# Gated cross-attention followed by a gated top-two mixture-of-experts layer

A Trainium2 kernel in raw Bass, and a series of changes to it. Each change is traced through the code, then its result is given.

Pool, ACT, DVE and PE run `each_step` over eight groups of four sequences as a software pipeline: the `LAG_*` constants delay attention, routing and sending by whole steps, and the helpers `group` and `sequence` return `None` outside the valid range. Routing picks two experts per token. ACT and DVE assemble rows in `xr`, DVE computes row numbers in `posi`, and Pool scatters the rows to `rows` in HBM. A plan then divides the rows into 72 slots; SP loads slots through the ring `xg`, the expert network runs under `each_slot`, and Pool scatters the results from `yo` to `picked`. Finally SP loads `picked` into `yb`, DVE adds both picks to `xs`, and ACT stores `xs`. All order between engines and DMAs comes from explicit semaphores with counted waits.

## The inputs

The reference program's inputs, by name, type and shape:

~~~text
x: float32 [32, 128, 128]
ctx_2048: float32 [32, 128, 256]
mask_BxS2_fk1: float32 [32, 128]
g_xattn: float32 [1]
g_ffn: float32 [1]
L0_xattn_W_src: float32 [256, 256]
L0_xattn_b_src: float32 [256]
L0_xattn_W_tgt: float32 [128, 128]
L0_xattn_b_tgt: float32 [128]
L0_xattn_W_out: float32 [128, 256]
L0_xattn_b_out: float32 [128]
L0_ffn_router_w: float32 [8, 128]
L0_ffn_w1: float32 [8, 128, 512]
L0_ffn_w2: float32 [8, 512, 128]
~~~

## The kernel

This version passes the check below. Parts that the changes do not touch are left out, as marked.

~~~python
from contextlib import ExitStack
import concourse.bass as bass
from concourse import mybir
F32 = mybir.dt.float32
BF16 = mybir.dt.bfloat16
U32 = mybir.dt.uint32
I32 = mybir.dt.int32
F32R = mybir.dt.float32r
ALU = mybir.AluOpType
ACT = mybir.ActivationFunctionType
AX = mybir.AxisListType
BATCH = 32
T = 128
D = 128
SRC = 256
FCH = SRC // 128
HEADS = 8
HD = D // HEADS
HALF = HEADS // 2
VPAD = 32
EXPERTS = 8
HID = 512
HCH = HID // 128
GROUP = 4
GROUPS = BATCH // GROUP
EPS = 1e-5
SCALE = float(HD) ** -0.5
MASKED = 1e30
LAG_PROJ = 4
LAG_SCORE = 6
LAG_PV = 7
LAG_O = 8
LAG_OUT = 3
LAG_ROUTE = 4
LAG_SEND = 5
STEADY = LAG_SEND
DRAINED = GROUPS + LAG_SEND + 1
ROW = D + 2
CAP = BATCH * T
REGION = CAP + 128
PICKS = 2 * BATCH * T
RING = 8
XRING = 4
LAG_UP = 2
LAG_HT = 3
LAG_DOWN = 4
SLOTS = -(-(PICKS // 128 + EXPERTS - 1) // RING) * RING
SPARE = SLOTS - PICKS // 128
NOWHERE = 1 << 20
W1_STEPS = range(GROUP, GROUP + EXPERTS)
def each_step(eng, body):
    for g in range(STEADY):
        for k in range(GROUP):
            body(g, k)
    with eng.Fori(STEADY, GROUPS) as g:
        for k in range(GROUP):
            body(g, k)
    for g in range(GROUPS, DRAINED):
        for k in range(GROUP):
            body(g, k)
def sequence(g, k, lag):
    n = GROUP * g + (k - lag)
    if isinstance(n, int) and not 0 <= n < BATCH:
        return None
    return n
def group(g, lag):
    n = g - lag
    if isinstance(n, int) and not 0 <= n < GROUPS:
        return None
    return n
def each_slot(eng, body):
    for r in range(RING):
        body(0, r)
    with eng.Fori(1, SLOTS // RING) as q:
        for r in range(RING):
            body(q, r)
    for r in range(LAG_DOWN):
        body(SLOTS // RING, r)
def slot_of(q, r, lag):
    j = RING * q + (r - lag)
    if isinstance(j, int) and not 0 <= j < SLOTS:
        return None
    return j
def wait(eng, sem, value):
    if not isinstance(value, int) or value > 0:
        eng.wait_ge(sem, value)
def gated_cross_attention_moe(nc, x, ctxT, mask, weights, vectors, w1, w2, ident_c, tables_c,
                              integers_c, rows, picked, out):
    with ExitStack() as stack:
        def sb(name, shape, dt=F32):
            return stack.enter_context(nc.sbuf_tensor(name, shape, dt))
        def bank(name, cols=512):
            return stack.enter_context(nc.psum_tensor(name, [128, cols], F32))
        def sem(name):
            return stack.enter_context(nc.semaphore(name))
# ... lines 96 to 169 left out
        tinv = sb("tinv", [128, GROUP])
        tw = sb("tw", [128, GROUP])
        sel = sb("sel", [128, 2, GROUP, EXPERTS])
        sel_b = sb("sel_b", [128, GROUP, EXPERTS], BF16)
        before = sb("before", [128, EXPERTS], BF16)
        picks = sb("picks", [128, EXPERTS])
        place = sb("place", [128, GROUP, EXPERTS])
        placed = sb("placed", [128, 2, GROUP, EXPERTS])
        pos = sb("pos", [128, 2, GROUP])
        posi = sb("posi", [128, 2, GROUP], I32)
        xr = sb("xr", [128, 2, GROUP, ROW])
        total = sb("total", [128, EXPERTS])
        more = sb("more", [128, EXPERTS, BATCH])
        nslots = sb("nslots", [128, EXPERTS])
        upto = sb("upto", [128, EXPERTS, EXPERTS])
        ends = sb("ends", [128, EXPERTS])
        past = sb("past", [128, SLOTS, EXPERTS])
        gone = sb("gone", [128, SLOTS, EXPERTS])
        sexp = sb("sexp", [128, SLOTS])
        sgone = sb("sgone", [128, SLOTS])
        srow = sb("srow", [128, SLOTS])
        slot_row = sb("slot_row", [128, SLOTS], I32)
        slot_exp = sb("slot_exp", [128, SLOTS], I32)
        prow = sb("prow", [128, EXPERTS])
        pad_row = sb("pad_row", [128, EXPERTS], I32)
        w1h = sb("w1h", [128, EXPERTS, HID], F32R)
        w1l = sb("w1l", [128, EXPERTS, HID], F32R)
        xg = sb("xg", [128, RING, ROW])
        xh = sb("xh", [128, XRING, 128], F32R)
        xl = sb("xl", [128, XRING, 128], F32R)
        yo = sb("yo", [128, RING, D])
        hid = probT[:, :, 0:HCH, :]
        hidT = probT[:, :, HCH:2 * HCH, :]
        yb = prob[:, :, :, :].rearrange("p r (b k) d -> p r b k d", k=2)
        ps_score = [bank("ps_score0"), bank("ps_score1")]
        ps_pT = [bank("ps_pT0"), bank("ps_pT1")]
        ps_xT = bank("ps_xT")
        ps_proj = bank("ps_proj")
        ps_o = bank("ps_o")
        ps_tail = bank("ps_tail")
        ps_y = [ps_proj, ps_o]
        ps_x = [ps_xT, ps_tail]
        s_ident = sem("s_ident")
# ... lines 213 to 222 left out
        s_gate = sem("s_gate")
        s_setup = sem("s_setup")
        s_pad0 = sem("s_pad0")
        s_pen = sem("s_pen")
        s_late = sem("s_late")
        s_st1 = sem("s_st1")
        s_nm1 = sem("s_nm1")
        s_ln1 = sem("s_ln1")
        s_rs1 = sem("s_rs1")
        s_xn = sem("s_xn")
        s_xb = sem("s_xb")
        s_xT = sem("s_xT")
        s_xnT = sem("s_xnT")
        s_proj = sem("s_proj")
        s_k = sem("s_k")
        s_q = sem("s_q")
        s_v = sem("s_v")
        s_xo = sem("s_xo")
        s_kb = sem("s_kb")
# ... lines 242 to 260 left out
        s_x2n = sem("s_x2n")
        s_x2Tp = sem("s_x2Tp")
        s_x2nT = sem("s_x2nT")
        s_xr = sem("s_xr")
        s_lg = sem("s_lg")
        s_rt = sem("s_rt")
        s_lexp = sem("s_lexp")
        s_rank = sem("s_rank")
        s_pos = sem("s_pos")
        s_send = sem("s_send")
        s_pads = sem("s_pads")
        s_total = sem("s_total")
        s_plan = sem("s_plan")
        s_w1h = sem("s_w1h")
        s_w1l = sem("s_w1l")
        f_load = [sem(f"f_load{i}") for i in range(RING)]
        f_xT = sem("f_xT")
        f_xh = sem("f_xh")
        f_xl = sem("f_xl")
        f_up = sem("f_up")
        f_gelu = sem("f_gelu")
        f_hT = sem("f_hT")
        f_hTs = sem("f_hTs")
        f_down = sem("f_down")
        f_y = sem("f_y")
        f_send = [sem(f"f_send{i}") for i in range(RING)]
        f_settled = sem("f_settled")
        s_yb = [sem(f"s_yb{i}") for i in range(2)]
        s_y1 = sem("s_y1")
        s_y2 = sem("s_y2")
        s_out = sem("s_out")
        ROUTE = 23
        STATS = 2 * GROUP
        POS = 5
        SEND = 16 * 2 * GROUP
        PLAN = 16
        PAD_ROWS = 3
        x_v = x.rearrange("b t d -> t b d")
        out_v = out.rearrange("b t d -> t b d")
        picked_v = picked.rearrange("(b t k) d -> t b k d", t=T, k=2)
        mask_v = mask.rearrange("b t -> (b t)").unsqueeze(0)
        GT = GROUP * T
        def flat(ap):
            return ap.rearrange("p a b -> p (a b)")
        def heads(ap):
            return ap.rearrange("p (h s) -> p h s", h=HALF)
        def seqs(ap):
            return ap.rearrange("p (b s) -> p b s", b=GROUP)
        block = stack.enter_context(nc.Block())
        @block.sync
        def _(sp):
            def row_of(at, highest):
                return nc.values_load(
                    at, engines=[mybir.EngineType.SP], min_val=0, max_val=highest,
                    skip_runtime_bounds_check_because="no expert has more than CAP rows, and no "
                    "slot past an expert's last one starts behind SPARE slots of zeros")
            sp.dma_start(xs[:, 0:GROUP, :], x_v[:, 0:GROUP, :]).then_inc(s_x, 16)
            sp.dma_start(ident[:, :], ident_c).then_inc(s_ident, 16)
            sp.dma_start(wts[:, :], weights).then_inc(s_wts, 16)
            sp.dma_start(vecs[:, :], vectors.broadcast_to([128, 2 * D + 2])).then_inc(s_wts, 16)
            for b in range(2):
                sp.dma_start(ctxs[:, b, :, :], ctxT[:, b, :, :]).then_inc(s_ctx[b], 16)
            sp.dma_start(maskbc[:, 0:GT], mask_v[:, 0:GT].broadcast_to([128, GT])).then_inc(s_mask0, 16)
            sp.dma_start(tables[:, :], tables_c).then_inc(s_tables, 16)
            sp.dma_start(maskrow[:, :], mask_v).then_inc(s_tables, 16)
            for b in range(2, GROUP):
                sp.dma_start(ctxs[:, b, :, :], ctxT[:, b, :, :]).then_inc(s_ctx[b], 16)
            sp.dma_start(maskbc[:, GT:BATCH * T], mask_v[:, GT:BATCH * T]
                         .broadcast_to([128, BATCH * T - GT])).then_inc(s_mask, 16)
            sp.dma_start(integers[:, :], integers_c).then_inc(s_ints, 16)
            sp.dma_start(w1s[:, :, :], w1.rearrange("e d h -> d e h")).then_inc(s_ffnw, 16)
            with sp.Fori(1, GROUPS) as g:
                sp.wait_ge(s_x, 16 * g)
                sp.dma_start(xs[:, bass.ds(GROUP * g, GROUP), :],
                             x_v[:, bass.ds(GROUP * g, GROUP), :]).then_inc(s_x, 16)
                for b in range(GROUP):
                    sp.wait_ge(s_proj, GROUP * g + (b - GROUP + 1))
                    sp.dma_start(ctxs[:, b, :, :],
                                 ctxT[:, bass.ds(GROUP * g + b, 1), :, :]
                                 .rearrange("p o c t -> p (o c) t")).then_inc(s_ctx[b], 16)
            for e in range(EXPERTS):
                sp.dma_start(w2s[:, e, :, :], w2[e, :, :].rearrange("(c p) d -> p c d", p=128)
                             ).then_inc(s_ffnw, 16)
            sp.wait_ge(s_pad0, 2)
            sp.dma_start(rows[EXPERTS * REGION:EXPERTS * REGION + 128 * SPARE, :]
                         .rearrange("(i p) c -> p i c", p=128),
                         padrow[:, :].unsqueeze(1).broadcast_to([128, SPARE, ROW])).then_inc(s_pads, 16)
            sp.wait_ge(s_plan, PAD_ROWS)
            for e in range(EXPERTS):
                r = row_of(pad_row[0:1, e:e + 1], EXPERTS * REGION - 128)
                sp.dma_start(rows[bass.ds(r, 128), :], padrow[:, :]).then_inc(s_pads, 16)
            sp.wait_ge(s_plan, PLAN)
            sp.wait_ge(s_pads, 16 * (1 + EXPERTS))
            sp.wait_ge(s_send, SEND * GROUPS)
            def load(j, r, first):
                at = row_of(slot_row[0:1, j:j + 1] if isinstance(j, int)
                            else slot_row[0:1, bass.ds(j, 1)], (EXPERTS + 1) * REGION - 128)
                if not first:
                    sp.wait_ge(f_send[r], 2 * (j - r))
                sp.dma_start(xg[:, r, :], rows[bass.ds(at, 128), :]).then_inc(f_load[r], 16)
            for r in range(RING):
                load(r, r, True)
            with sp.Fori(1, SLOTS // RING) as q:
                for r in range(RING):
                    load(RING * q + r, r, False)
            for r in range(RING):
                sp.wait_ge(f_send[r], 16 * (SLOTS // RING))
            for j in range(2):
                sp.dma_start(yb[:, j, :, :, :], picked_v[:, GROUP * j:GROUP * (j + 1), :, :]
                             ).then_inc(s_yb[j], 16)
            with sp.Fori(1, GROUPS // 2) as q:
                for j in range(2):
                    G = 2 * q + j
                    sp.wait_ge(s_y2, G - 1)
                    sp.dma_start(yb[:, j, :, :, :], picked_v[:, bass.ds(GROUP * G, GROUP), :, :]
                                 ).then_inc(s_yb[j], 16)
            sp.wait_ge(s_out, 16 * GROUPS)
        @block.gpsimd
        def _(pool):
            nc.gpsimd.memset(minus_half[:, :], -0.5).then_inc(s_zero, 1)
            nc.gpsimd.memset(onesrow[:, :], 0.0).then_inc(s_zero, 1)
            nc.gpsimd.memset(vals[:, :, :, :], 0.0).then_inc(s_zero, 1)
            nc.gpsimd.memset(penalty[:, :], 0.0).then_inc(s_zero, 1)
            pool.wait_ge(s_zero, 4)
            nc.gpsimd.memset(onesrow[0:1, :], 1.0).then_inc(s_pool0, 1)
            nc.gpsimd.memset(vals[:, :, :, HD:HD + 1], 1.0).then_inc(s_pool0, 1)
            def step(g, k):
                G = group(g, 0)
                if k == 1 and G is not None:
                    pool.wait_ge(s_ln1, G + 1)
                    wait(pool, s_xn, GROUP * G)
                    nc.gpsimd.tensor_tensor(rs1[:, :], ve1[:, :], minus_half[:, :],
                                            ALU.pow).then_inc(s_rs1, 1)
                if isinstance(g, int) and (g, k) == (0, 2):
                    pool.wait_ge(s_tables, 32)
                    nc.gpsimd.tensor_scalar(penalty[0:1, :], maskrow[:, :], -1.0, MASKED,
                                            ALU.add, ALU.mult).then_inc(s_pen, 1)
                G = group(g, LAG_OUT)
                if k == 2 and G is not None:
                    pool.wait_ge(s_ln2, G + 1)
                    wait(pool, s_x2n, GROUP * G)
                    nc.gpsimd.tensor_tensor(rs2[:, :], ve2[:, :], minus_half[:, :],
                                            ALU.pow).then_inc(s_rs2, 1)
                G = group(g, LAG_SEND)
                if k in (0, 1) and G is not None:
                    pool.wait_ge(s_pos, POS * G + 4)
                    pool.wait_ge(s_rt, ROUTE * G + ROUTE)
                    pool.wait_ge(s_xr, 2 * G + 2)
                    settled()
                    for b in range(GROUP):
                        nc.gpsimd.indirect_dma_start(
                            out=rows, out_offset=bass.IndirectOffsetOnAxis(ap=posi[:, k, b:b + 1], axis=0),
                            in_=xr[:, k, b, :], in_offset=None).then_inc(s_send, 16)
                n = sequence(g, k, LAG_PROJ)
                if n is not None:
                    r = (k - LAG_PROJ) % 2
                    pool.wait_ge(s_k, n + 1)
                    wait(pool, s_sc, 2 * (n - 1))
                    nc.gpsimd.tensor_tensor(
                        kblk[:, r, :, :], kT[:, r, :].unsqueeze(1).broadcast_to([128, HEADS, T]),
                        headmask.unsqueeze(2).broadcast_to([128, HEADS, T]),
                        ALU.mult).then_inc(s_kb, 1)
                G = group(g, 0)
                if k == 3 and G is not None:
                    if isinstance(g, int) and g == 0:
                        pool.wait_ge(s_setup, 2)
                    pool.wait_ge(s_xn, GROUP * G + GROUP)
                    nc.gpsimd.tensor_tensor(
                        xs[:, bass.ds(GROUP * G, GROUP), :], xs[:, bass.ds(GROUP * G, GROUP), :],
                        bout_g[:, :].unsqueeze(1).broadcast_to([128, GROUP, D]),
                        ALU.add).then_inc(s_xb, 1)
            bound = pool.to_reg(PICKS - 1)
            carriers = []
            def settled():
                carriers.append(None)
                c = len(carriers) % 32
                return nc.gpsimd.tensor_tensor(pscratch[0:1, c:c + 1], minus_half[0:1, 0:1],
                                               minus_half[0:1, 0:1], ALU.add)
            each_step(pool, step)
            def send(j, r):
                pool.wait_ge(f_y, j + 1)
                wait(pool, f_settled, j)
                settled().then_inc(f_settled, 1)
                nc.gpsimd.indirect_dma_start(
                    out=picked, out_offset=bass.IndirectOffsetOnAxis(
                        ap=xg[:, r, D + 1:D + 2].bitcast(I32), axis=0),
                    in_=yo[:, r, :], in_offset=None, bounds_check=bound,
                    oob_is_err=False).then_inc(f_send[r], 16)
            for r in range(RING):
                send(r, r)
            with pool.Fori(1, SLOTS // RING) as q:
                for r in range(RING):
                    send(RING * q + r, r)
        @block.scalar
        def _(act):
            act.wait_ge(s_wts, 32)
            nc.scalar.activation(tgates[:, :], gates[:, :], ACT.Tanh).then_inc(s_gate, 1)
            def step(g, k):
                G = group(g, LAG_ROUTE)
                if k == 2 and G is not None:
                    wait(act, s_send, SEND * G)
                    for i in range(2):
                        nc.scalar.activation(xr[:, i, :, 0:D], x2n[:, :, :], ACT.Copy).then_inc(s_xr, 1)
                n = sequence(g, k, LAG_PROJ)
                if n is not None:
                    act.wait_ge(s_xT, n + 1)
                    wait(act, s_proj, n - 1)
                    nc.scalar.activation(xnT[:, (k - LAG_PROJ) % 2, :], ps_xT[:, 0:T],
                                         ACT.Copy).then_inc(s_xnT, 1)
                G = group(g, LAG_OUT)
                if k == 0 and G is not None:
                    act.wait_ge(s_onTp, G + 1)
                    wait(act, s_oproj, G)
                    nc.scalar.activation(flat(onT[:, :, :]), ps_tail[:, :], ACT.Copy).then_inc(s_onT, 1)
                if k == 3 and G is not None:
                    act.wait_ge(s_x2Tp, G + 1)
                    wait(act, s_lg, G)
                    nc.scalar.activation(flat(x2nT[:, :, :]), ps_tail[:, :],
                                         ACT.Copy).then_inc(s_x2nT, 1)
                n = sequence(g, k, LAG_PV)
                if n is not None:
                    r = (k - LAG_PV) % 2
                    wait(act, s_pv, n - 1)
                    for h in range(2):
                        act.wait_ge(s_pT, 2 * n + (h + 1))
                        nc.scalar.activation(flat(probT[:, r, HALF * h:HALF * (h + 1), :]),
                                             ps_pT[h][:, :], ACT.Copy).then_inc(s_pTs, 1)
                n = sequence(g, k, LAG_SCORE)
                if n is not None:
                    r = (k - LAG_SCORE) % 2
                    for h in range(2):
                        act.wait_ge(s_cen, 2 * n + (h + 1))
                        p = flat(prob[:, r, HALF * h:HALF * (h + 1), :])
                        nc.scalar.activation(p, p, ACT.Exp, scale=SCALE).then_inc(s_exp, 1)
                G = group(g, LAG_ROUTE)
                if k == 2 and G is not None:
                    act.wait_ge(s_rt, ROUTE * G + 2)
                    nc.scalar.activation(flat(lexp[:, :, :]), flat(lcen[:, :, :]),
                                         ACT.Exp).then_inc(s_lexp, 1)
                if isinstance(g, int) and GROUP * g + k in W1_STEPS:
                    e = GROUP * g + k - W1_STEPS[0]
                    act.wait_ge(s_ffnw, 16)
                    nc.scalar.activation(w1h[:, e, :], w1s[:, e, :], ACT.Copy).then_inc(s_w1h, 1)
                n = sequence(g, k, LAG_PV)
                if n is not None:
                    act.wait_ge(s_pv, n + 1)
                    wait(act, s_o, n)
                    nc.scalar.activation(flat(oT[:, :, :]), ps_o[:, 0:2 * T], ACT.Copy).then_inc(s_oT, 1)
            each_step(act, step)
            def work(q, r):
                j = slot_of(q, r, 0)
                if j is not None:
                    act.wait_ge(f_xT, j + 1)
                    wait(act, f_up, j - XRING + 1)
                    nc.scalar.activation(xh[:, r % XRING, :], ps_x[r % 2][:, 0:128],
                                         ACT.Copy).then_inc(f_xh, 1)
                j = slot_of(q, r, LAG_UP)
                if j is not None:
                    i = (r - LAG_UP) % 2
                    act.wait_ge(f_up, j + 1)
                    wait(act, f_hT, j - 1)
                    nc.scalar.activation(hid[:, i, :, :], heads(ps_score[i][:, :]),
                                         ACT.Gelu).then_inc(f_gelu, 1)
            each_slot(act, work)
            for G in range(GROUPS):
                act.wait_ge(s_y2, G + 1)
                act.dma_start(out_v[:, GROUP * G:GROUP * (G + 1), :],
                              xs[:, GROUP * G:GROUP * (G + 1), :]).then_inc(s_out, 16)
        @block.vector
        def _(dve):
            carriers = []
            def settled():
                carriers.append(None)
                c = len(carriers) % 32
                nc.vector.memset(scratch[:, c:c + 1], 0.0)
            def statistics(G, s, st, mv, ve, nm, done, used):
                wait(dve, used, GROUP * G)
                settled()
                for b in range(GROUP):
# ... lines 540 to 546 left out
                nc.vector.tensor_scalar(nm[:, :], mv[:, :, 0], -1.0, None, ALU.mult).then_inc(done[0], 1)
                nc.vector.tensor_scalar(ve[:, :], mv[:, :, 1], EPS, None, ALU.add).then_inc(done[1], 1)
            def early_setup():
                dve.wait_ge(s_gate, 1)
                nc.vector.tensor_scalar(flat(wout_g[:, :, :]), wout, tgates[:, 0:1], None,
                                        ALU.mult).then_inc(s_setup, 1)
                nc.vector.tensor_scalar(bout_g[:, :], bout, tgates[:, 0:1], None,
                                        ALU.mult).then_inc(s_setup, 1)
            def late_setup():
                nc.vector.memset(padrow[:, 0:D], 0.0).then_inc(s_pad0, 1)
                nc.vector.memset(before[:, :], 0.0).then_inc(s_late, 1)
                nc.vector.memset(ones_b[:, :], 1.0).then_inc(s_late, 1)
                nc.vector.memset(rsum[:, :, :], 1.0).then_inc(s_late, 1)
                dve.wait_ge(s_tables, 32)
                dve.wait_ge(s_ints, 16)
                nc.vector.tensor_copy(padrow[:, D:ROW].bitcast(I32), padmeta).then_inc(s_pad0, 1)
                nc.vector.tensor_copy(strict_b[:, :], strict).then_inc(s_late, 1)
                nc.vector.tensor_scalar(regions[:, :], iota8, float(REGION), None, ALU.mult).then_inc(s_late, 1)
                dve.wait_ge(s_late, 5)
                settled()
            def normalise(G, seqs_of, dst, nm, rs, done):
                for b in seqs_of:
                    nc.vector.tensor_scalar(
                        dst[:, b, :], xs[:, bass.ds(GROUP * G + b, 1), :].rearrange("p o d -> p (o d)"),
                        nm[:, b:b + 1], rs[:, b:b + 1], ALU.add, ALU.mult).then_inc(done, 1)
            def route(G):
                at = [0]
                def then(ins):
                    at[0] += 1
                    ins.then_inc(s_rt, 1)
                def done(back=0):
                    dve.wait_ge(s_rt, ROUTE * G + (at[0] - back))
                logits = seqs(ps_tail[:, :])[:, :, 0:EXPERTS]
                def per_expert(ap):
                    return ap.unsqueeze(2).broadcast_to([128, GROUP, EXPERTS])
                dve.wait_ge(s_lg, G + 1)
# ... lines 583 to 606 left out
                experts = iota8.unsqueeze(1).broadcast_to([128, GROUP, EXPERTS])
                wait(dve, s_pos, POS * G)
                for i in range(2):
                    then(nc.vector.tensor_tensor(sel[:, i, :, :], experts, per_expert(topf[:, :, i]),
                                                 ALU.is_equal))
                then(nc.vector.reciprocal(tinv[:, :], tsum[:, :]))
                done()
                then(nc.vector.tensor_tensor(sel_b[:, :, :], sel[:, 0, :, :], sel[:, 1, :, :], ALU.add))
                then(nc.vector.tensor_scalar(tw[:, :], tinv[:, :], tgates[:, 1:2], None, ALU.mult))
                done()
                then(nc.vector.tensor_reduce(picks[:, :], sel_b[:, :, :].rearrange("p b e -> p e b"),
                                             AX.X, ALU.add))
                wait(dve, s_send, SEND * G)
                then(nc.vector.tensor_tensor(
                    xr[:, :, :, D].rearrange("p k b -> p b k"), top[:, :, 0:2],
                    tw[:, :].unsqueeze(2).broadcast_to([128, GROUP, 2]), ALU.mult))
                then(nc.vector.tensor_copy(
                    xr[:, :, :, D + 1].bitcast(I32),
                    dest[:, bass.ds(GROUP * G, GROUP), :].rearrange("p b k -> p k b")))
                done()
                assert at[0] == ROUTE
            def position(G):
                dve.wait_ge(s_rank, G + 1)
                wait(dve, s_send, SEND * G)
                nc.vector.tensor_tensor(
                    place[:, :, :], ps_tail[:, 0:GROUP * EXPERTS].rearrange("p (b e) -> p b e", b=GROUP),
                    regions[:, :].unsqueeze(1).broadcast_to([128, GROUP, EXPERTS]),
                    ALU.add).then_inc(s_pos, 1)
                dve.wait_ge(s_pos, POS * G + 1)
                nc.vector.tensor_tensor(
                    placed[:, :, :, :], sel[:, :, :, :],
                    place[:, :, :].unsqueeze(1).broadcast_to([128, 2, GROUP, EXPERTS]),
                    ALU.mult).then_inc(s_pos, 1)
                dve.wait_ge(s_pos, POS * G + 2)
                nc.vector.tensor_reduce(pos[:, :, :], placed[:, :, :, :], AX.X, ALU.add).then_inc(s_pos, 1)
                dve.wait_ge(s_pos, POS * G + 3)
                nc.vector.tensor_copy(posi[:, :, :], pos[:, :, :]).then_inc(s_pos, 1)
                nc.vector.tensor_tensor(before[:, :], before[:, :], picks[:, :], ALU.add).then_inc(s_pos, 1)
                dve.wait_ge(s_pos, POS * G + POS)
            def plan():
                at = [0]
                def then(ins):
                    at[0] += 1
                    ins.then_inc(s_plan, 1)
                    dve.wait_ge(s_plan, at[0])
                dve.wait_ge(s_total, 1)
                then(nc.vector.tensor_copy(total[:, :], ps_tail[:, 0:EXPERTS]))
                then(nc.vector.tensor_tensor(prow[:, :], total[:, :], regions[:, :], ALU.add))
                then(nc.vector.tensor_copy(pad_row[:, :], prow[:, :]))
                then(nc.vector.tensor_scalar(srow[:, 0:BATCH], iota[:, 0:BATCH], 128.0, None, ALU.mult))
                then(nc.vector.tensor_tensor(
                    more[:, :, :], total[:, :].unsqueeze(2).broadcast_to([128, EXPERTS, BATCH]),
                    srow[:, 0:BATCH].unsqueeze(1).broadcast_to([128, EXPERTS, BATCH]), ALU.is_gt))
                then(nc.vector.tensor_reduce(nslots[:, :], more[:, :, :], AX.X, ALU.add))
                then(nc.vector.tensor_tensor(
                    upto[:, :, :], below,
                    nslots[:, :].unsqueeze(1).broadcast_to([128, EXPERTS, EXPERTS]), ALU.mult))
                then(nc.vector.tensor_reduce(ends[:, :], upto[:, :, :], AX.X, ALU.add))
                then(nc.vector.tensor_tensor(
                    past[:, :, :], iota[:, 0:SLOTS].unsqueeze(2).broadcast_to([128, SLOTS, EXPERTS]),
                    ends[:, :].unsqueeze(1).broadcast_to([128, SLOTS, EXPERTS]), ALU.is_ge))
                then(nc.vector.tensor_tensor(
                    gone[:, :, :], past[:, :, :],
                    nslots[:, :].unsqueeze(1).broadcast_to([128, SLOTS, EXPERTS]), ALU.mult))
                then(nc.vector.tensor_reduce(sexp[:, :], past[:, :, :], AX.X, ALU.add))
                then(nc.vector.tensor_reduce(sgone[:, :], gone[:, :, :], AX.X, ALU.add))
                then(nc.vector.tensor_tensor(srow[:, :], iota[:, 0:SLOTS], sgone[:, :], ALU.subtract))
                then(nc.vector.tensor_scalar(sgone[:, :], srow[:, :], 128.0, None, ALU.mult))
                then(nc.vector.scalar_tensor_tensor(slot_row[:, :], sexp[:, :], float(REGION),
                                                    sgone[:, :], ALU.mult, ALU.add))
                then(nc.vector.tensor_scalar(slot_exp[:, :], sexp[:, :], float(EXPERTS - 1), None,
                                             ALU.min))
                assert at[0] == PLAN
            def step(g, k):
                G = group(g, LAG_SEND)
                if k == 0 and G is not None:
                    position(G)
                G = group(g, LAG_OUT)
                if k == 2 and G is not None:
                    dve.wait_ge(s_rs2, G + 1)
                    dve.wait_ge(s_nm2, G + 1)
                    wait(dve, s_x2Tp, G)
                    wait(dve, s_xr, 2 * G)
                    normalise(G, range(GROUP), x2n, nm2, rs2, s_x2n)
                G = group(g, 0)
# ... lines 692 to 726 left out
                if n is not None:
                    r = (k - LAG_PROJ) % 2
                    cols = bass.ds(n * T, T)
                    if isinstance(n, int) and n in (0, GROUP):
                        dve.wait_ge(s_mask0 if n == 0 else s_mask, 16)
                    dve.wait_ge(s_proj, n + 1)
                    wait(dve, s_kb, n - 1)
                    nc.vector.scalar_tensor_tensor(kT[:, r, :], ps_proj[:, 0:T], bkey,
                                                   maskbc[:, cols], ALU.add, ALU.mult).then_inc(s_k, 1)
                    wait(dve, s_sc, 2 * (n - 1))
                    nc.vector.scalar_tensor_tensor(qT[:, r, :], ps_proj[:, T:2 * T], bqry,
                                                   maskbc[:, cols], ALU.add, ALU.mult).then_inc(s_q, 1)
                    wait(dve, s_pv, n - 3)
                    nc.vector.tensor_tensor(
                        vals[:, (k - LAG_PROJ) % 4, :, 0:HD],
                        ps_proj[:, 2 * T:3 * T].rearrange("p (h c) -> p h c", c=HD),
                        bval.rearrange("p (h c) -> p h c", c=HD), ALU.add).then_inc(s_v, 1)
                    dve.wait_ge(s_xb, g)
                    x1 = xs[:, bass.ds(n, 1), :].rearrange("p o d -> p (o d)")
                    nc.vector.tensor_tensor(x1, ps_proj[:, 3 * T:4 * T], x1, ALU.add).then_inc(s_xo, 1)
                G = group(g, 0)
                if k == 0 and G is not None:
                    dve.wait_ge(s_x, 16 * (G + 1))
                    statistics(G, s_st1, st1, mv1, ve1, nm1, (s_nm1, s_ln1), s_xn)
                G = group(g, LAG_OUT)
                if k == 1 and G is not None:
                    dve.wait_ge(s_oproj, G + 1)
                    wait(dve, s_xo, GROUP * G + GROUP)
                    x4 = xs[:, bass.ds(GROUP * G, GROUP), :]
                    nc.vector.tensor_tensor(x4, seqs(ps_tail[:, :]), x4, ALU.add).then_inc(s_x2, 1)
                    dve.wait_ge(s_x2, G + 1)
                    statistics(G, s_st2, st2, mv2, ve2, nm2, (s_nm2, s_ln2), s_x2n)
                G = group(g, LAG_ROUTE)
                if k == 2 and G is not None:
                    route(G)
                G = group(g, 0)
# ... lines 763 to 789 left out
                    nc.vector.tensor_copy(hidT[:, i, :, :], heads(ps_pT[i][:, :])).then_inc(f_hTs, 1)
                j = slot_of(q, r, LAG_DOWN)
                if j is not None:
                    i = (r - LAG_DOWN) % RING
                    dve.wait_ge(f_down, j + 1)
                    wait(dve, f_send[i], 2 * (j - i))
                    nc.vector.tensor_scalar(yo[:, i, :], ps_y[i % 2][:, 0:D], xg[:, i, D:D + 1], None,
                                            ALU.mult).then_inc(f_y, 1)
            each_slot(dve, work)
            def add_picks(q):
                for j in range(2):
                    G = 2 * q + j
                    x4 = xs[:, bass.ds(GROUP * G, GROUP), :]
                    dve.wait_ge(s_yb[j], 16 * (q + 1))
                    nc.vector.tensor_tensor(x4, x4, yb[:, j, :, 0, :], ALU.add).then_inc(s_y1, 1)
                    dve.wait_ge(s_y1, G + 1)
                    nc.vector.tensor_tensor(x4, x4, yb[:, j, :, 1, :], ALU.add).then_inc(s_y2, 1)
            with dve.Fori(0, GROUPS // 2) as q:
                add_picks(q)
        @block.tensor
        def _(pe):
            pe.wait_ge(s_ident, 16)
            def step(g, k):
                n = sequence(g, k, LAG_PROJ)
                if n is not None:
                    pe.wait_ge(s_xn, n + 1)
                    wait(pe, s_xnT, n)
                    nc.tensor.transpose(ps_xT[:, 0:T], xn[:, (k - LAG_PROJ) % GROUP, :],
                                        ident[:, :]).then_inc(s_xT, 1)
                G = group(g, LAG_OUT)
# ... lines 820 to 831 left out
                G = group(g, LAG_ROUTE)
                if k == 2 and G is not None:
                    pe.wait_ge(s_x2nT, G + 1)
                    wait(pe, s_x2, min(G + 2, GROUPS) if isinstance(G, int) else G + 2)
                    wait(pe, s_pos, POS * (G - 1) + 1)
                    for b in range(GROUP):
                        last = nc.tensor.matmul(ps_tail[:, b * 128:(b + 1) * 128], x2nT[:, b, :],
# ... lines 839 to 856 left out
                G = group(g, LAG_OUT)
                if k == 0 and G is not None:
                    pe.wait_ge(s_on, GROUP * G + GROUP)
                    wait(pe, s_x2nT, G)
                    wait(pe, s_pos, POS * (G - 2) + 1)
                    for b in range(GROUP):
                        last = nc.tensor.transpose(ps_tail[:, b * T:(b + 1) * T], on[:, b, :], ident[:, :])
# ... lines 864 to 910 left out
                G = group(g, LAG_ROUTE)
                if k == 3 and G is not None:
                    pe.wait_ge(s_rt, ROUTE * G + 21)
                    if isinstance(G, int) and G == 0:
                        pe.wait_ge(s_late, 5)
                    pe.wait_ge(s_x2nT, min(G + 2, GROUPS) if isinstance(G, int) else G + 2)
                    nc.tensor.matmul(ps_tail[:, 0:GROUP * EXPERTS], strict_b[:, :], flat(sel_b[:, :, :]),
                                     start=True, stop=False)
# ... lines 919 to 927 left out
            each_step(pe, step)
            pe.wait_ge(s_pos, POS * GROUPS)
            nc.tensor.matmul(ps_tail[:, 0:EXPERTS], ones_b[:, :], before[:, :], start=True,
                             stop=True).then_inc(s_total, 1)
# ... lines 932 to 934 left out
            def experts_of(first, count):
                at = (slot_exp[0:1, first:first + count] if isinstance(first, int)
                      else slot_exp[0:1, bass.ds(first, count)])
                _, values = nc.values_load_multi_w_load_instructions(
                    at, engines=[mybir.EngineType.PE], min_val=0, max_val=EXPERTS - 1,
                    skip_runtime_bounds_check_because="the plan takes the minimum with the last expert")
                return [bass.ds(v, 1) for v in values]
# ... lines 942 to 949 left out
                def expert(lag):
                    return turn["experts"][r - lag - turn["first"]]
# ... lines 952 to 988 left out
def kernel(x, ctx_2048, mask_BxS2_fk1, g_xattn, g_ffn, L0_xattn_W_src, L0_xattn_b_src,
# ... lines 990 to 998 left out
    def chunks(a):
        return np.concatenate([a[:128], a[128:]], axis=1)
    dest = np.arange(PICKS, dtype=np.int32).reshape(BATCH, T, 2).transpose(1, 0, 2).reshape(T, -1)
    arrays = {
# ... lines 1003 to 1010 left out
        "tables_c": np.concatenate([
            np.kron(np.eye(HEADS), np.ones((HD, 1))), np.tile(np.arange(SLOTS + EXPERTS), (128, 1)),
            np.triu(np.ones((128, 128)), 1),
            np.tile(np.tril(np.ones((EXPERTS, EXPERTS))).reshape(1, -1), (128, 1))],
            axis=1).astype(np.float32),
        "integers_c": np.concatenate([dest, np.tile(np.array([0, NOWHERE], np.int32), (128, 1))], axis=1),
# ... lines 1017 to 1019 left out
    args = {k: nc.dram_tensor(k, a.shape, mybir.dt.from_np(a.dtype), kind="ExternalInput").ap()
            for k, a in arrays.items()}
    out = nc.dram_tensor("out", [BATCH, T, D], F32, kind="ExternalOutput").ap()
    rows = nc.dram_tensor("rows", [(EXPERTS + 1) * REGION, ROW], F32, kind="Internal").ap()
    picked = nc.dram_tensor("picked", [PICKS, D], F32, kind="Internal").ap()
# ... lines 1025 to 1028 left out
~~~

## The check

Each version is built for the chip and then run in the instruction-level simulator with its race detector on. The run must end, and the outputs must be finite and agree with the reference within bounds. A version can fail by a data race (a PSUM bank conflict among them), a semaphore race, a deadlock, NaN or inf, wrong values, a read of memory that it has not written, or a refusal by the build. The simulator fills memory that was never written with NaN and refuses most reads of bytes that still belong to an earlier tile.

## Change 1, to the kernel above

This one passes the check and is taken as given; a later change starts from it.

~~~diff
--- before.py
+++ after.py
@@ -34,7 +34,7 @@
 LAG_ROUTE = 4
 LAG_SEND = 5
 STEADY = LAG_SEND
-DRAINED = GROUPS + LAG_SEND + 1
+DRAINED = GROUPS + LAG_SEND
 ROW = D + 2
 CAP = BATCH * T
 REGION = CAP + 128
~~~

## Change 2, on top of change 1

~~~diff
--- before.py
+++ after.py
@@ -68,6 +68,12 @@
     if isinstance(n, int) and not 0 <= n < GROUPS:
         return None
     return n
+def outbox(G):
+    shared = GROUPS - LAG_ROUTE
+    if not isinstance(G, int) or G <= shared:
+        return 0, G
+    i = (G - shared) % 2
+    return i, (G - shared - i) // 2 + (shared if i == 0 else 0)
 def each_slot(eng, body):
     for r in range(RING):
         body(0, r)
@@ -176,8 +182,8 @@
         place = sb("place", [128, GROUP, EXPERTS])
         placed = sb("placed", [128, 2, GROUP, EXPERTS])
         pos = sb("pos", [128, 2, GROUP])
-        posi = sb("posi", [128, 2, GROUP], I32)
-        xr = sb("xr", [128, 2, GROUP, ROW])
+        posi = sb("posi", [128, 2, 2, GROUP], I32)
+        xr = sb("xr", [128, 2, 2, GROUP, ROW])
         total = sb("total", [128, EXPERTS])
         more = sb("more", [128, EXPERTS, BATCH])
         nslots = sb("nslots", [128, EXPERTS])
@@ -267,7 +273,7 @@
         s_lexp = sem("s_lexp")
         s_rank = sem("s_rank")
         s_pos = sem("s_pos")
-        s_send = sem("s_send")
+        s_send = [sem(f"s_send{i}") for i in range(2)]
         s_pads = sem("s_pads")
         s_total = sem("s_total")
         s_plan = sem("s_plan")
@@ -285,7 +291,7 @@
         f_y = sem("f_y")
         f_send = [sem(f"f_send{i}") for i in range(RING)]
         f_settled = sem("f_settled")
-        s_yb = [sem(f"s_yb{i}") for i in range(2)]
+        s_yb = [sem(f"s_yb{i}") for i in range(GROUPS)]
         s_y1 = sem("s_y1")
         s_y2 = sem("s_y2")
         s_out = sem("s_out")
@@ -351,7 +357,8 @@
                 sp.dma_start(rows[bass.ds(r, 128), :], padrow[:, :]).then_inc(s_pads, 16)
             sp.wait_ge(s_plan, PLAN)
             sp.wait_ge(s_pads, 16 * (1 + EXPERTS))
-            sp.wait_ge(s_send, SEND * GROUPS)
+            for i, used in (outbox(GROUPS - 2), outbox(GROUPS - 1)):
+                sp.wait_ge(s_send[i], SEND * (used + 1))
             def load(j, r, first):
                 at = row_of(slot_row[0:1, j:j + 1] if isinstance(j, int)
                             else slot_row[0:1, bass.ds(j, 1)], (EXPERTS + 1) * REGION - 128)
@@ -402,15 +409,18 @@
                     nc.gpsimd.tensor_tensor(rs2[:, :], ve2[:, :], minus_half[:, :],
                                             ALU.pow).then_inc(s_rs2, 1)
                 G = group(g, LAG_SEND)
-                if k in (0, 1) and G is not None:
+                pick = k if not isinstance(G, int) or G < GROUPS - LAG_ROUTE else k - 2
+                if pick in (0, 1) and G is not None:
+                    i = outbox(G)[0]
                     pool.wait_ge(s_pos, POS * G + 4)
                     pool.wait_ge(s_rt, ROUTE * G + ROUTE)
                     pool.wait_ge(s_xr, 2 * G + 2)
                     settled()
                     for b in range(GROUP):
                         nc.gpsimd.indirect_dma_start(
-                            out=rows, out_offset=bass.IndirectOffsetOnAxis(ap=posi[:, k, b:b + 1], axis=0),
-                            in_=xr[:, k, b, :], in_offset=None).then_inc(s_send, 16)
+                            out=rows, out_offset=bass.IndirectOffsetOnAxis(
+                                ap=posi[:, i, pick, b:b + 1], axis=0),
+                            in_=xr[:, i, pick, b, :], in_offset=None).then_inc(s_send[i], 16)
                 n = sequence(g, k, LAG_PROJ)
                 if n is not None:
                     r = (k - LAG_PROJ) % 2
@@ -458,9 +468,11 @@
             def step(g, k):
                 G = group(g, LAG_ROUTE)
                 if k == 2 and G is not None:
-                    wait(act, s_send, SEND * G)
+                    box, used = outbox(G)
+                    wait(act, s_send[box], SEND * used)
                     for i in range(2):
-                        nc.scalar.activation(xr[:, i, :, 0:D], x2n[:, :, :], ACT.Copy).then_inc(s_xr, 1)
+                        nc.scalar.activation(xr[:, box, i, :, 0:D], x2n[:, :, :],
+                                             ACT.Copy).then_inc(s_xr, 1)
                 n = sequence(g, k, LAG_PROJ)
                 if n is not None:
                     act.wait_ge(s_xT, n + 1)
@@ -616,18 +628,20 @@
                 done()
                 then(nc.vector.tensor_reduce(picks[:, :], sel_b[:, :, :].rearrange("p b e -> p e b"),
                                              AX.X, ALU.add))
-                wait(dve, s_send, SEND * G)
+                box, used = outbox(G)
+                wait(dve, s_send[box], SEND * used)
                 then(nc.vector.tensor_tensor(
-                    xr[:, :, :, D].rearrange("p k b -> p b k"), top[:, :, 0:2],
+                    xr[:, box, :, :, D].rearrange("p k b -> p b k"), top[:, :, 0:2],
                     tw[:, :].unsqueeze(2).broadcast_to([128, GROUP, 2]), ALU.mult))
                 then(nc.vector.tensor_copy(
-                    xr[:, :, :, D + 1].bitcast(I32),
+                    xr[:, box, :, :, D + 1].bitcast(I32),
                     dest[:, bass.ds(GROUP * G, GROUP), :].rearrange("p b k -> p k b")))
                 done()
                 assert at[0] == ROUTE
             def position(G):
                 dve.wait_ge(s_rank, G + 1)
-                wait(dve, s_send, SEND * G)
+                box, used = outbox(G)
+                wait(dve, s_send[box], SEND * used)
                 nc.vector.tensor_tensor(
                     place[:, :, :], ps_tail[:, 0:GROUP * EXPERTS].rearrange("p (b e) -> p b e", b=GROUP),
                     regions[:, :].unsqueeze(1).broadcast_to([128, GROUP, EXPERTS]),
@@ -640,7 +654,7 @@
                 dve.wait_ge(s_pos, POS * G + 2)
                 nc.vector.tensor_reduce(pos[:, :, :], placed[:, :, :, :], AX.X, ALU.add).then_inc(s_pos, 1)
                 dve.wait_ge(s_pos, POS * G + 3)
-                nc.vector.tensor_copy(posi[:, :, :], pos[:, :, :]).then_inc(s_pos, 1)
+                nc.vector.tensor_copy(posi[:, box, :, :], pos[:, :, :]).then_inc(s_pos, 1)
                 nc.vector.tensor_tensor(before[:, :], before[:, :], picks[:, :], ALU.add).then_inc(s_pos, 1)
                 dve.wait_ge(s_pos, POS * G + POS)
             def plan():
~~~

The change gives `xr`, `posi` and `s_send` two boxes chosen by `outbox`, moves later groups' sends to `k` 2 and 3, and enlarges `s_yb`. Two things are to be checked: whether each `SEND * used` wait covers exactly the earlier sends from that box before `xr` or `posi` is rewritten, and whether the moved sends leave no circular wait among `pool`, `act` and `dve`.

`outbox` gives box 0 to groups 0 to 4 and 6, with `used` 0 to 4 and 5, and box 1 to groups 5 and 7, with `used` 0 and 1. `outbox` gets a symbolic `G` only for groups up to 3, where `(0, G)` is the same answer. One group sends eight scatters of 16, so `SEND` is 128 and `SEND * used` equals the earlier sends from that box. Group G's own scatters cannot fill the count: they need its `s_xr`, `s_rt` and `s_pos`, which are raised behind those waits. SP awaits 768 and 256, all 1024.

At `g = 8`, routing group 4 needs group 3, still sent at `k` 0 and 1. At `g = 9`, group 4 goes out at `k` 2 and 3, while group 5 routes into box 1 with a count of 0, so `wait` emits nothing. At `g = 10`, group 6 needs 640, finished by the sends of `g = 9`; at `g = 11`, group 7 needs 128 from `g = 10`. Pool computes `rs2` ahead of the sends of the same step, so `normalise` on `dve` never waits behind them. No circle closes.

Verdict: it passes the check.

Result: the version passed the check.

## Change 3, on top of change 2

~~~diff
--- before.py
+++ after.py
@@ -206,7 +206,9 @@
         yo = sb("yo", [128, RING, D])
         hid = probT[:, :, 0:HCH, :]
         hidT = probT[:, :, HCH:2 * HCH, :]
-        yb = prob[:, :, :, :].rearrange("p r (b k) d -> p r b k d", k=2)
+        yb = [half.rearrange("p (g b k d) -> p g b k d", b=GROUP, k=2, d=D)[:, g]
+              for half in (w1s[:, :, :].rearrange("p e h -> p (e h)"), maskbc[:, :])
+              for g in range(GROUPS // 2)]
         ps_score = [bank("ps_score0"), bank("ps_score1")]
         ps_pT = [bank("ps_pT0"), bank("ps_pT1")]
         ps_xT = bank("ps_xT")
@@ -235,6 +237,7 @@
         s_nm1 = sem("s_nm1")
         s_ln1 = sem("s_ln1")
         s_rs1 = sem("s_rs1")
+        s_mr1 = sem("s_mr1")
         s_xn = sem("s_xn")
         s_xb = sem("s_xb")
         s_xT = sem("s_xT")
@@ -296,6 +299,7 @@
         s_y2 = sem("s_y2")
         s_out = sem("s_out")
         ROUTE = 23
+        SELECTED = 18
         STATS = 2 * GROUP
         POS = 5
         SEND = 16 * 2 * GROUP
@@ -331,6 +335,8 @@
             sp.dma_start(maskrow[:, :], mask_v).then_inc(s_tables, 16)
             for b in range(2, GROUP):
                 sp.dma_start(ctxs[:, b, :, :], ctxT[:, b, :, :]).then_inc(s_ctx[b], 16)
+            sp.wait_ge(s_x, 16)
+            sp.dma_start(xs[:, GROUP:2 * GROUP, :], x_v[:, GROUP:2 * GROUP, :]).then_inc(s_x, 16)
             sp.dma_start(maskbc[:, GT:BATCH * T], mask_v[:, GT:BATCH * T]
                          .broadcast_to([128, BATCH * T - GT])).then_inc(s_mask, 16)
             sp.dma_start(integers[:, :], integers_c).then_inc(s_ints, 16)
@@ -372,15 +378,8 @@
                     load(RING * q + r, r, False)
             for r in range(RING):
                 sp.wait_ge(f_send[r], 16 * (SLOTS // RING))
-            for j in range(2):
-                sp.dma_start(yb[:, j, :, :, :], picked_v[:, GROUP * j:GROUP * (j + 1), :, :]
-                             ).then_inc(s_yb[j], 16)
-            with sp.Fori(1, GROUPS // 2) as q:
-                for j in range(2):
-                    G = 2 * q + j
-                    sp.wait_ge(s_y2, G - 1)
-                    sp.dma_start(yb[:, j, :, :, :], picked_v[:, bass.ds(GROUP * G, GROUP), :, :]
-                                 ).then_inc(s_yb[j], 16)
+            for G in range(GROUPS):
+                sp.dma_start(yb[G], picked_v[:, GROUP * G:GROUP * (G + 1), :, :]).then_inc(s_yb[G], 16)
             sp.wait_ge(s_out, 16 * GROUPS)
         @block.gpsimd
         def _(pool):
@@ -409,7 +408,7 @@
                     nc.gpsimd.tensor_tensor(rs2[:, :], ve2[:, :], minus_half[:, :],
                                             ALU.pow).then_inc(s_rs2, 1)
                 G = group(g, LAG_SEND)
-                pick = k if not isinstance(G, int) or G < GROUPS - LAG_ROUTE else k - 2
+                pick = {1: 0, 3: 1}.get(k) if isinstance(G, int) and G == GROUPS - 3 else k
                 if pick in (0, 1) and G is not None:
                     i = outbox(G)[0]
                     pool.wait_ge(s_pos, POS * G + 4)
@@ -810,16 +809,12 @@
                     nc.vector.tensor_scalar(yo[:, i, :], ps_y[i % 2][:, 0:D], xg[:, i, D:D + 1], None,
                                             ALU.mult).then_inc(f_y, 1)
             each_slot(dve, work)
-            def add_picks(q):
-                for j in range(2):
-                    G = 2 * q + j
-                    x4 = xs[:, bass.ds(GROUP * G, GROUP), :]
-                    dve.wait_ge(s_yb[j], 16 * (q + 1))
-                    nc.vector.tensor_tensor(x4, x4, yb[:, j, :, 0, :], ALU.add).then_inc(s_y1, 1)
-                    dve.wait_ge(s_y1, G + 1)
-                    nc.vector.tensor_tensor(x4, x4, yb[:, j, :, 1, :], ALU.add).then_inc(s_y2, 1)
-            with dve.Fori(0, GROUPS // 2) as q:
-                add_picks(q)
+            for G in range(GROUPS):
+                x4 = xs[:, GROUP * G:GROUP * (G + 1), :]
+                dve.wait_ge(s_yb[G], 16)
+                nc.vector.tensor_tensor(x4, x4, yb[G][:, :, 0, :], ALU.add).then_inc(s_y1, 1)
+                dve.wait_ge(s_y1, G + 1)
+                nc.vector.tensor_tensor(x4, x4, yb[G][:, :, 1, :], ALU.add).then_inc(s_y2, 1)
         @block.tensor
         def _(pe):
             pe.wait_ge(s_ident, 16)
~~~

The change places `yb` over `w1s` and `maskbc`, unrolls the final loads and adds, adds an early load of `xs` group 1, re-times sends, and declares `s_mr1` and `SELECTED`. Two things are to be checked: whether each `s_x` count still implies that the group read from `xs` has landed and is not written again, and whether `w1s` and `maskbc` are dead when `yb` loads start.

The first load of `xs` brings `s_x` to 16. The new lines wait for that 16 and load `xs[:, GROUP:2 * GROUP, :]`, which takes `s_x` to 32. `sp.Fori(1, GROUPS)` still starts at `g = 1`: there `sp.wait_ge(s_x, 16 * g)` asks for 16, already reached, and the load writes sequences 4 to 7 again. No SP line between the two loads waits for 32. The Trainium skill's page "DMA: Bandwidth & Descriptors" states that a later write on one engine's queue may finish before an earlier one; the ordering that a kernel author has is the completion semaphore. The two writes to `xs` are unordered.

The shifted count is a second fault, and harms a chip: `dve.wait_ge(s_x, 16 * (G + 1))` asks 48 for group 2, and the repeated load of group 1 supplies it. That count is out of reach until the repeated load has been issued, so the unordered write is met first.

The `yb` loads follow `f_send[r]` at 144 for all eight `r`, after every slot's output, when `w1s` and `maskbc` are dead. The data race on `xs` comes long before.

Verdict: it fails with a data race.

Result: the version failed with a data race.

~~~text
RaceCondition: Single-core race (core 0)
WRITE(xs) without proper synchronization with prior op WRITE(xs) that updates s_x to 32, but this WRITE only waited on s_x >= 16. Both are SDMA packets (numbered per (queue, engine) ring, over the whole run, in the order their producers registered them): prior is packets on HWDGE queue of SP (qSPDynamicHW) engines 0,1,2,3,4,5,6,7,8,9,10,11,12,13,14,15 (#11 on engine 0); current is packets on HWDGE queue of SP (qSPDynamicHW) engines 0,1,2,3,4,5,6,7,8,9,10,11,12,13,14,15 (#15 on engine 0): same ring (engine 0), but no packet from #11 up to (not including) #15 carries DMB or WB, and a bit on the  [cut]
[cut]
~~~

## Change 4, on top of change 2

~~~diff
--- before.py
+++ after.py
@@ -291,7 +291,7 @@
         f_y = sem("f_y")
         f_send = [sem(f"f_send{i}") for i in range(RING)]
         f_settled = sem("f_settled")
-        s_yb = [sem(f"s_yb{i}") for i in range(GROUPS)]
+        s_yb = [sem(f"s_yb{i}") for i in range(2)]
         s_y1 = sem("s_y1")
         s_y2 = sem("s_y2")
         s_out = sem("s_out")
@@ -409,7 +409,7 @@
                     nc.gpsimd.tensor_tensor(rs2[:, :], ve2[:, :], minus_half[:, :],
                                             ALU.pow).then_inc(s_rs2, 1)
                 G = group(g, LAG_SEND)
-                pick = k if not isinstance(G, int) or G < GROUPS - LAG_ROUTE else k - 2
+                pick = {1: 0, 3: 1}.get(k) if isinstance(G, int) and G == GROUPS - 3 else k
                 if pick in (0, 1) and G is not None:
                     i = outbox(G)[0]
                     pool.wait_ge(s_pos, POS * G + 4)
~~~

The change returns `s_yb` to two semaphores and sends every group at `k` 0 and 1, except group `GROUPS - 3`, which is sent at 1 and 3. Two things are to be checked: whether both picks of every group are sent exactly once without a circular wait on `s_pos`, `s_rt`, `s_xr` or `s_send`, and whether all uses of `s_yb` index only 0 and 1.

`GROUPS - 3` is 5, and group 5 is sent at `g = 10`: the dictionary gives pick 0 at `k = 1`, pick 1 at `k = 3` and `None` otherwise. All other groups, symbolic ones included, use `pick = k`, so each pick goes out once. Group 4's scatters at `g = 9` need `s_pos` 24 from `position(4)` at `k = 0`, and `s_rt` 115 and `s_xr` 10 from `g = 8`. Group 5's need `s_pos` 29, and `position(5)` waits for no send because box 1 has `used` 0. Between its picks Pool computes `rs2` for group 7, which `normalise` needs at `k = 2`. ACT's copy of group 6 there awaits `s_send[0]` at 640, complete with group 4. Group 7's routing at `g = 11` awaits `s_send[1]` at 128, complete with `g = 10`, `k = 3`. None of these waits points forward.

The loads and `add_picks` index `s_yb` with `j` from `range(2)`. Each semaphore receives one load before the loop and three inside it, 64 in all, against waits of 16 to 64. `sp.wait_ge(s_y2, G - 1)` holds a load until group `G - 2`, the last user of that half, is added.

Verdict: it passes the check.

Result: the version passed the check.

## Change 5, on top of change 2

~~~diff
--- before.py
+++ after.py
@@ -206,7 +206,9 @@
         yo = sb("yo", [128, RING, D])
         hid = probT[:, :, 0:HCH, :]
         hidT = probT[:, :, HCH:2 * HCH, :]
-        yb = prob[:, :, :, :].rearrange("p r (b k) d -> p r b k d", k=2)
+        yb = [half.rearrange("p (g b k d) -> p g b k d", b=GROUP, k=2, d=D)[:, g]
+              for half in (w1s[:, :, :].rearrange("p e h -> p (e h)"), maskbc[:, :])
+              for g in range(GROUPS // 2)]
         ps_score = [bank("ps_score0"), bank("ps_score1")]
         ps_pT = [bank("ps_pT0"), bank("ps_pT1")]
         ps_xT = bank("ps_xT")
@@ -372,15 +374,8 @@
                     load(RING * q + r, r, False)
             for r in range(RING):
                 sp.wait_ge(f_send[r], 16 * (SLOTS // RING))
-            for j in range(2):
-                sp.dma_start(yb[:, j, :, :, :], picked_v[:, GROUP * j:GROUP * (j + 1), :, :]
-                             ).then_inc(s_yb[j], 16)
-            with sp.Fori(1, GROUPS // 2) as q:
-                for j in range(2):
-                    G = 2 * q + j
-                    sp.wait_ge(s_y2, G - 1)
-                    sp.dma_start(yb[:, j, :, :, :], picked_v[:, bass.ds(GROUP * G, GROUP), :, :]
-                                 ).then_inc(s_yb[j], 16)
+            for G in range(GROUPS):
+                sp.dma_start(yb[G], picked_v[:, GROUP * G:GROUP * (G + 1), :, :]).then_inc(s_yb[G], 16)
             sp.wait_ge(s_out, 16 * GROUPS)
         @block.gpsimd
         def _(pool):
@@ -409,7 +404,7 @@
                     nc.gpsimd.tensor_tensor(rs2[:, :], ve2[:, :], minus_half[:, :],
                                             ALU.pow).then_inc(s_rs2, 1)
                 G = group(g, LAG_SEND)
-                pick = k if not isinstance(G, int) or G < GROUPS - LAG_ROUTE else k - 2
+                pick = {1: 0, 3: 1}.get(k) if isinstance(G, int) and G == GROUPS - 3 else k
                 if pick in (0, 1) and G is not None:
                     i = outbox(G)[0]
                     pool.wait_ge(s_pos, POS * G + 4)
@@ -810,16 +805,12 @@
                     nc.vector.tensor_scalar(yo[:, i, :], ps_y[i % 2][:, 0:D], xg[:, i, D:D + 1], None,
                                             ALU.mult).then_inc(f_y, 1)
             each_slot(dve, work)
-            def add_picks(q):
-                for j in range(2):
-                    G = 2 * q + j
-                    x4 = xs[:, bass.ds(GROUP * G, GROUP), :]
-                    dve.wait_ge(s_yb[j], 16 * (q + 1))
-                    nc.vector.tensor_tensor(x4, x4, yb[:, j, :, 0, :], ALU.add).then_inc(s_y1, 1)
-                    dve.wait_ge(s_y1, G + 1)
-                    nc.vector.tensor_tensor(x4, x4, yb[:, j, :, 1, :], ALU.add).then_inc(s_y2, 1)
-            with dve.Fori(0, GROUPS // 2) as q:
-                add_picks(q)
+            for G in range(GROUPS):
+                x4 = xs[:, GROUP * G:GROUP * (G + 1), :]
+                dve.wait_ge(s_yb[G], 16)
+                nc.vector.tensor_tensor(x4, x4, yb[G][:, :, 0, :], ALU.add).then_inc(s_y1, 1)
+                dve.wait_ge(s_y1, G + 1)
+                nc.vector.tensor_tensor(x4, x4, yb[G][:, :, 1, :], ALU.add).then_inc(s_y2, 1)
         @block.tensor
         def _(pe):
             pe.wait_ge(s_ident, 16)
~~~

The change places eight `yb` buffers over `w1s` and `maskbc`, unrolls the final loads and adds with one `s_yb` semaphore per group, and re-times the sends. Two things are to be checked: whether every read of `w1s` and `maskbc` is ordered before the `yb` loads through the `f_send` waits, and whether the new `pick` schedule sends both picks of each group once without a circular wait.

`half.rearrange` cuts each region's 4096 floats into four buffers of 1024, eight in all. SP issues their loads after `f_send[r]` reaches 144 for eight `r`, that is after 72 slots. Each slot's send waits for `f_y`, which DVE raises behind the `maskbc` reads for `kT` and `qT`; the last `f_y` also follows every left-out DVE line. ACT copies `w1s` into `w1h` in steps 4 to 11, ahead of its first `xr` copy at `g = 4`; Pool's scatters wait for `s_xr`, and SP waits for both `s_send` totals. The Trainium skill's page "PSUM — Partial Sum Buffer" states that ScalarE and VectorE queues are strict FIFO, so these reads precede the loads. Each `s_yb[G]` gets one 16 and one wait for 16.

Group 5, at `g = 10`, sends pick 0 at `k = 1` and pick 1 at `k = 3`; the others send at `k` 0 and 1. Routing group 5 at `g = 9` needs no send from box 1. Routing group 6 at `g = 10` needs 640, filled by group 4 at `g = 9`; routing group 7 at `g = 11` needs 128, filled at `g = 10`. Pool's `rs2` at `k = 2` precedes pick 1, so `normalise` proceeds and no circle forms.

Verdict: it passes the check.

Result: the version passed the check.
